# A change to a kernel

A Trainium2 kernel in raw Bass. Each change is traced through the code before it is run; then its result is given, and at the end why.

## The inputs

From the reference program:

~~~python
kernel_name = 'mk_conv_attn_hybrid_d4_conv_nchw256_r4_144818'
~~~

The reference program's inputs, by name, type and shape:

~~~text
x: float32 [8, 64, 16, 16]
L0_conv_Wg: float32 [32, 64]
L0_conv_bg: float32 [32]
L0_conv_Wt: float32 [32, 64]
L0_conv_bt: float32 [32]
L0_conv_Wp: float32 [32, 64]
L0_conv_bp: float32 [32]
L0_conv_Ww: float32 [64, 32]
L0_conv_bw: float32 [64]
L0_conv_gamma: float32 [64]
L0_conv_beta: float32 [64]
L1_conv_w3: float32 [64, 64, 3, 3]
L1_conv_w1: float32 [64, 64, 1, 1]
L1_conv_b11: float32 [64]
L1_conv_b12: float32 [64]
L1_conv_b13: float32 [64]
L1_conv_b21: float32 [64]
L1_conv_b22: float32 [64]
L1_conv_b23: float32 [64]
L1_conv_g1: float32 [64]
L1_conv_be1: float32 [64]
L1_conv_m1: float32 [64]
L1_conv_v1: float32 [64]
L1_conv_g2: float32 [64]
L1_conv_be2: float32 [64]
L1_conv_m2: float32 [64]
L1_conv_v2: float32 [64]
L1_conv_a1: float32 [64]
L1_conv_a2: float32 [64]
L2_attn_Wq: float32 [64, 512]
L2_attn_Wk: float32 [64, 512]
L2_attn_Wv: float32 [64, 512]
L2_attn_Wu: float32 [512, 64]
L2_attn_bu: float32 [64]
L2_ffn_gate_w: float32 [64, 8]
L2_ffn_gate_b: float32 [8]
L2_ffn_W1: float32 [8, 64, 128]
L2_ffn_b1: float32 [8, 128]
L2_ffn_W2: float32 [8, 128, 64]
L2_ffn_b2: float32 [8, 64]
L3_attn_W_Q: float32 [64, 64]
L3_attn_W_V: float32 [64, 64]
L3_attn_W_O: float32 [64, 64]
L3_ffn_gate_w: float32 [64, 16]
L3_ffn_gate_b: float32 [16]
L3_ffn_w1: float32 [16, 64, 128]
L3_ffn_w2: float32 [16, 64, 128]
L3_ffn_w3: float32 [16, 128, 64]
~~~

## The kernel

This version passes the check below. Parts that the changes do not touch are left out, as marked.

~~~python
from contextlib import ExitStack
import math
import numpy as np
import concourse.bass as bass
from concourse import mybir
F32 = mybir.dt.float32
F32R = mybir.dt.float32r
BF16 = mybir.dt.bfloat16
ALU = mybir.AluOpType
ACT = mybir.ActivationFunctionType
AX = mybir.AxisListType
P = 128
B, C, IMG = 8, 64, 16
N = IMG * IMG
G, J, U = 2, B // 2, N // P
TILES = B * U
TOK = B * N
IC = 32
POOLED = N // 4
HEADS = 8
EXP2, EXP3, HID = 8, 16, 128
# ... lines 22 to 27 stand in the diff
LEVELS = 3
THETA = 10000.0
PAD = IMG + 2
EPS_BN, EPS_LN, EPS_VAR, EPS_L2 = 1e-5, 1e-5, 1e-6, 1e-8
PAIRS = G * HEADS // 2
NEWTON = (J - 1) * PAIRS
SPLIT_A_ROUND = EXP3 // (J - 1)
# ... lines 35 to 48 left out
    low = (10 * C * np.finfo(np.float32).eps) ** 2 / C
    scales = []
    for _ in range(NEWTON):
        scale = 2.0 / (1.0 + max(low, 1e-2)) if low < 0.9 else 1.0
        scales.append(scale)
        low = min(scale * v * (2.0 - scale * v) for v in (low, 1.0))
# ... lines 55 to 59 left out
        at, w = CO[name]
# ... lines 61 to 65 left out
    half = C // 2
# ... lines 67 to 93 left out
    count = np.zeros((N, 9), np.float32)
    count[:, :NB] = np.clip(tok[:, None] - BLK * np.arange(NB)[None, :], 0, BLK)
    count[:, NB] = 1
    put("count", by_tile(count))
# ... lines 98 to 103 left out
    put("scale", by_tile(1.0 / np.sqrt(float(C)) / np.sqrt(tok + 1.0)))
    return out
def hybrid_kernel(nc, io, out):
    ctx = ExitStack()
    with ctx:
# ... lines 109 to 111 left out
        def S(name):
            if name not in sems:
                sems[name] = ctx.enter_context(nc.semaphore(name))
            return sems[name]
# ... lines 116 to 122 left out
        ident = con("ident")
        x0 = sb("x0", [P, J * N])
        def over(at, name, shape, dt=F32):
# ... lines 126 to 153 left out
        f_both = sb("f_both", [P, 2, TILES, POOLED])
# ... lines 155 to 157 left out
        f_prob = sb("f_prob", [P, TILES, POOLED])
# ... lines 159 to 162 left out
        x1 = sb("x1", [P, J * N])
# ... lines 164 to 169 left out
        va_vb = sb("va_vb", [P, 2 * J * N])
        va, vb = va_vb[:, 0:J * N], va_vb[:, J * N:2 * J * N]
        prob = va_vb[:].rearrange("p (k u n) -> p k u n", k=4, u=U)
        r1 = sb("r1", [P, J * N])
        x2 = sb("x2", [P, J * N])
        T = sb("T", [P, TILES, C])
        ln6 = sb("ln6", [P, TILES, 6])
        lnc = sb("lnc", [P, 8, TILES])
        xn = sb("xn", [P, TILES, C])
        XS = sb("XS", [P, TILES * P], F32R)
# ... lines 180 to 199 left out
        nsX = sb("nsX", [P, 3, C])
# ... lines 201 to 204 left out
        zeros = sb("zeros", [P, HID])
        ones64 = sb("ones64", [C, P])
        eyedup = sb("eyedup", [C, P])
        gw2 = sb("gw2", [P, EXP2])
        gb2 = sb("gb2", [P, EXP2])
        gw3 = sb("gw3", [P, EXP3])
        gb3 = sb("gb3", [P, EXP3])
        logit = sb("logit", [P, TILES, EXP3])
        top8 = sb("top8", [P, TILES, 8])
        gexp = x2[:, TILES * EXP3:2 * TILES * EXP3].rearrange("p (t e) -> p t e", e=EXP3)
        gsel = x2[:, 0:TILES * EXP3].rearrange("p (t e) -> p t e", e=EXP3)
        gates = sb("gates", [P, TILES, C])
        gcol = sb("gcol", [P, 2, TILES])
# ... lines 218 to 223 left out
        gates_row2 = nc.dram_tensor("gates_row2", [EXP2, TOK], F32, kind="Internal").ap()
        gates_row3 = nc.dram_tensor("gates_row3", [EXP3, TOK], F32, kind="Internal").ap()
        gT = over(at_folded, "gT", [P, 8, P])
        hid_al = over(at_folded + 4 * 2 * HEADS * C, "hid_al", [P, 2, CHUNK])
# ... lines 228 to 233 stand in the diff
        hid += [a[:, k * CHUNK:(k + 1) * CHUNK] for a in (theta_qk, probT_rot) for k in range(4)]
        act_out = wy[:].rearrange("p (a n) -> p a n", a=2)
# ... lines 236 to 259 left out
        ps = ctx.enter_context(nc.psum_tensor("ps", [P, 8, 512], F32))
        def banks(a, b):
            return ps[:, a:b, :].rearrange("p a n -> p (a n)")
        def upto(eng, name, j, a_round, more):
            if isinstance(j, int) and j * a_round + more <= 0:
# ... lines 265 to 273 stand in the diff
                if in_loop:
                    in_loop(j)
                for k in range(2, 2 + PAIRS):
# ... lines 277 to 282 stand in the diff
                done[0] += 1
                ins.then_inc(S(name), 1)
# ... lines 285 to 290 stand in the diff
                act.activation(tiles_of(stack, p, odd)[h], ps[h, bank, 0:2 * P].rearrange("p (t n) -> p t n", n=P),
                               ACT.Copy).then_inc(S(signal), 1)
# ... lines 293 to 299 stand in the diff
        def tiles_of(stack, p, odd):
            return stack[:, p * CHUNK:(p + 1) * CHUNK].rearrange("p (t o n) -> p t o n", o=2, n=P)[:, :, odd, :]
        @block.sync
        def _(sp):
            def load(dst, src, name):
                sp.dma_start(dst, src).then_inc(S(name), 16)
# ... lines 306 to 330 left out
            sp.wait_ge(S("b2_zeroed"), 1)
# ... lines 332 to 335 left out
            load(out3[:], io["f3_out"].rearrange("(e p) n -> p e n", p=P), "out_loaded")
            sp.wait_ge(S("folded"), 2)
            sp.wait_ge(S("wsign_ready"), 4)
# ... lines 339 to 358 stand in the diff
                sp.dma_start(out[:, s], yfin[:, s]).then_inc(S("stored"), 16)
            sp.wait_ge(S("stored"), 32)
        def split_weights(gp, hl, raw, experts, loaded, high, split):
            gp.wait_ge(S(loaded), 16)
            for k, e in enumerate(experts):
                gp.tensor_copy(hl[:, 0, e], raw[:, e]).then_inc(S(high), 1)
                gp.wait_ge(S(high), k + 1)
# ... lines 366 to 372 stand in the diff
            return (q // 2 + 4) % 8
        def projected(half, pair=None):
# ... lines 375 to 395 left out
        def attention_pool(gp):
# ... lines 397 to 411 left out
            def step(j, k, there):
                in_loop = not isinstance(j, int)
                if in_loop:
                    newton_z(j, k - 2)
                i = k - 4
                so_far = j * SPLIT_A_ROUND + i if in_loop else EXP3 - 1
                expert = bass.ds(so_far, 1) if in_loop else slice(so_far, so_far + 1)
                splits = (in_loop and 0 <= i < SPLIT_A_ROUND) or (not in_loop and j == J - 1 and k == 2)
                if there(k + 1):
                    scale_rows(j, 2 * k + 2)
                    if splits:
                        split_high_of(expert)
                        gp.wait_ge(S("w3_high"), so_far + 1)
                    scale_rows(j, 2 * k + 3)
                    if splits:
                        split_low_of(expert)
# ... lines 428 to 431 left out
        def _(gp):
            gp.memset(phi[:], 0.0).then_inc(S("blocks_zeroed"), 1)
            gp.memset(gw[:], 0.0).then_inc(S("blocks_zeroed"), 1)
# ... lines 435 to 442 stand in the diff
            gp.wait_ge(S("attn_loaded"), 80)
# ... lines 444 to 463 stand in the diff
        def stream_half(b):
# ... lines 465 to 489 stand in the diff
            dst = pT[:, n % 4].rearrange("p u n -> p (u n)")
            src = ps[:, 3 + n % 2, :]
            if n % 2 == 0:
                eng.activation(dst, src, ACT.Copy).then_inc(S("pT_even"), 1)
            else:
                eng.tensor_copy(dst, src).then_inc(S("pT_odd"), 1)
        def attention_act(act):
# ... lines 497 to 501 left out
            def exponentials(j, n):
                upto(act, "max_ready", j, 2 * PAIRS, n + 1)
                upto(act, "p_turned", j, 2 * PAIRS, n - 3)
                for u in range(U):
                    ins = act.activation(prob[:, n % 4, u, :], ps[:, 1 + n % 2, u * N:(u + 1) * N], ACT.Exp,
# ... lines 507 to 516 left out
            def step(j, k, there):
                if there(k + 2):
                    key_high(j, k + 2)
                if there(k + 1):
                    exponentials(j, 2 * k + 2)
                if there(k):
                    transposed_copy(act, j, 2 * k)
                if k % 4 == 3 and there(k + 1):
                    value_copy(j, (k + 1) // 4, 0)
                if k % 4 == 0 and there(k):
                    value_copy(j, k // 4, 1)
                if there(k + 1):
# ... lines 529 to 535 stand in the diff
            for p in range(2):
# ... lines 537 to 582 left out
            act.activation(T[:, 0:8, :].rearrange("p t c -> p (t c)"), ps[:, 4, :],
# ... lines 584 to 592 stand in the diff
                act.activation(hid[kk % RING], ps[:, kk % 4, :], ACT.Gelu,
                               bias=out2[:, e, C:C + 1]).then_inc(S("f2_act"), 1)
            def silu(kk):
                act.wait_ge(S("f3_h_ready"), kk + 1)
                if kk >= 2:
                    act.wait_ge(S("f3_glu"), kk - 1)
# ... lines 599 to 612 stand in the diff
                    for a in range(2):
                        ins = act.activation(
                            QK[:, a, 8 * half + 4 * pair:8 * half + 4 * pair + 4].rearrange("p (b g) h c -> p b g (h c)", g=2),
                            projected(half, pair)[:, :, :, a * C:(a + 1) * C], ACT.Copy)
                    ins.then_inc(S("qk_evac"), 1)
# ... lines 618 to 622 left out
            act.activation(n2[:, 1, :], n2[:, 0, :], ACT.Sqrt).then_inc(S("norm_ready"), 1)
            act.wait_ge(S("qk8_ready"), 1)
            both = ps[:, 0, 0:B * NB].rearrange("p (b n) -> p b n", n=NB)
            act.activation(q8[:], both[0:C],
                           ACT.Copy).then_inc(S("qk8_evac"), 1)
            act.activation(k8[:], both[C:P],
                           ACT.Copy).then_inc(S("qk8_evac"), 1)
            act.wait_ge(S("F8_ready"), 1)
            act.activation(F8[:], ps[0:NB, 1, 0:64], ACT.Copy).then_inc(S("F8_evac"), 1)
            act.wait_ge(S("a_var_ready"), 1)
            act.activation(s9[:, 3], s9[:, 2], ACT.Sqrt).then_inc(S("a_std_ready"), 1)
            act.wait_ge(S("z_ready"), 1)
# ... lines 635 to 642 stand in the diff
            act.activation(yfin[:, 0:512], ps[:, 6, :], ACT.Copy).then_inc(S("out_ready_act"), 1)
# ... lines 644 to 678 stand in the diff
                upto(pe, "kl_ready", j, PAIRS, k)
# ... lines 680 to 738 left out
            def newton_b():
# ... lines 740 to 745 stand in the diff
                    scores(j, 2 * k + 2)
                if in_loop:
                    upto(pe, "nsx_ready", j, PAIRS, k)
                if there(k + 2):
                    keys(j, k + 2)
                if in_loop:
                    newton_a()
                if there(k):
                    turn(j, 2 * k)
                if there(k + 1):
                    scores(j, 2 * k + 3)
                if k % 4 == 3 and there(k + 1):
                    value(j, (k + 1) // 4, 0)
                if k % 4 == 0 and there(k):
                    value(j, k // 4, 1)
                if k % 4 == 1 and there(k - 2):
# ... lines 762 to 767 stand in the diff
                    newton_b()
                if there(k - 1):
                    products(j, k - 1)
            pe.wait_ge(S("fold_split"), 3)
# ... lines 772 to 778 stand in the diff
                pe.matmul(ps[C * (c % 2):C * (c % 2) + C, 6 + c // 2, t * P:(t + 1) * P], T[:, q, :], ident,
                          start=(t == 0), stop=False, skip_group_check=True)
        def sums_of(c):
# ... lines 782 to 788 stand in the diff
                    mm = pe.matmul(ps[:, kk % 4, :], w2hl[:, s, e], XS[:, c * CHUNK:(c + 1) * CHUNK],
# ... lines 790 to 826 stand in the diff
        def ffn3_pe(pe):
            def hidden(kk):
                e, c = kk // CHUNKS, kk % CHUNKS
                if kk >= 3:
                    pe.wait_ge(S("f3_glu"), kk - 2)
                for w in range(2):
                    for s in range(2):
                        mm = pe.matmul(ps[:, 2 * (kk % 3) + w, :], w3hl[:, s, e, w * HID:(w + 1) * HID],
                                       XS[:, c * CHUNK:(c + 1) * CHUNK], start=(s == 0), stop=(s == 1))
                mm.then_inc(S("f3_h_ready"), 1)
            def output(kk):
                e, c = kk // CHUNKS, kk % CHUNKS
                half, bank = sums_of(c)
                pe.wait_ge(S("f3_hid_ready"), kk + 1)
                pe.matmul(ps[half, bank, :], out3[:, e, :], hid[kk % RING], start=False,
                          stop=False, skip_group_check=True).then_inc(S("f3_out_chunk"), 1)
# ... lines 843 to 850 stand in the diff
            for k in range(0, CHUNKS * EXP3, GROUP):
                for kk in range(k, k + GROUP):
                    output(kk)
                for kk in range(k + RING, k + RING + GROUP):
                    if kk < CHUNKS * EXP3:
                        hidden(kk)
        def l3_pe(pe):
# ... lines 858 to 864 stand in the diff
                if q % 2 == 1:
# ... lines 866 to 909 left out
        def _(pe):
# ... lines 911 to 980 left out
            for p in range(2):
                pe.wait_ge(S("x2_ready"), p + 1)
                for t in range(4 * p, 4 * p + 4):
                    mm = pe.transpose(ps[:, 4 + p, (t % 4) * P:(t % 4 + 1) * P],
                                      x2[:, t * P:(t + 1) * P], ident)
# ... lines 986 to 998 stand in the diff
                for t in range(CT):
# ... lines 1000 to 1011 stand in the diff
                z = projected(half)
                cos = con("cos").rearrange("p (u g c) -> p u g c", u=U, g=G)
                for u in range(U):
                    for a, dst in ((0, m_a), (1, m_d)):
                        ins = tt(by_round(dst, half).rearrange("p j (u g c) -> p j u g c", u=U, g=G)[:, :, u],
# ... lines 1017 to 1117 left out
        def _(dve):
            step = step_of(dve, "dve_step")
            tt, ts, stt = dve.tensor_tensor, dve.tensor_scalar, dve.scalar_tensor_tensor
            def wide(c, n=C, t=TILES):
                return c.unsqueeze(2).broadcast_to([P, t, n])
# ... lines 1123 to 1231 left out
            def query_or_key(part, h):
                return qkvw[:, part, 0:P].rearrange("p (a h c) -> p a h c", a=2, h=2)[:, :, h, :]
            def split_projections():
                dve.wait_ge(S("vo_done"), 1)
                dve.wait_ge(S("l3_loaded"), 48)
                for high, low, raw in ((query_or_key(0, 0), query_or_key(1, 0), wq3[:].rearrange("p (a c) -> p a c", a=2)),
                                       (qkvw[:, 0, P:192], qkvw[:, 1, P:192], ps[:, 7, 0:C])):
                    step(dve.tensor_copy(high, raw))
                    tt(low, raw, high.bitcast(F32), ALU.subtract).then_inc(S("qkvw_ready"), 2)
            split_projections()
# ... lines 1242 to 1291 stand in the diff
                dve.wait_ge(S("ln_low"), 1 if isinstance(j, int) else 4)
                src = XS[:].bitcast(F32).rearrange("p (j u g n) -> p j u g n", j=J, u=U, g=G)
                at = j + m // 2
                at = slice(at, at + 1) if isinstance(at, int) else bass.ds(at, 1)
                dve.tensor_copy(xcur[:, m % 2, :].rearrange("p (u n) -> p u n", u=U).unsqueeze(1),
                                src[:, at, :, m % 2, :]).then_inc(S("xcur_ready"), 1)
# ... lines 1298 to 1333 left out
            def attention_step(j, k, there):
# ... lines 1335 to 1351 left out
                    transposed_copy(dve, j, 2 * k + 1)
                if there(k + 1):
# ... lines 1354 to 1383 stand in the diff
                    dve.wait_ge(S("f3_out_chunk"), kk - RING + 1)
                tt(hid[kk % RING], ps[:, 2 * (kk % 3) + 1, :], act_out[:, kk % 2, :], ALU.mult).then_inc(S("f3_glu"), 1)
            dve.wait_ge(S("f3_out_chunk"), CHUNKS * EXP3)
            dve.tensor_copy(yfin[:, 512:1024], ps[:, 7, :]).then_inc(S("out_ready_vec"), 1)
def kernel(**inputs):
# ... lines 1389 to 1393 left out
    def rows(v):
# ... lines 1395 to 1397 left out
    nothing = np.zeros(IC, np.float32)
# ... lines 1399 to 1457 left out
~~~

## The check

Each version is built for the chip and then run in the instruction-level simulator with its race detector on. The run must end, and the outputs must be finite and agree with the reference within bounds. A version can fail by a data race, a semaphore race, a deadlock, NaN or inf, wrong values, a read of memory that it has not written, or a refusal by the build. The simulator fills memory that was never written with NaN and refuses most reads of bytes that still belong to an earlier tile.

## Change 1, to the kernel above

~~~diff
--- before.py
+++ after.py
@@ -22,6 +22,12 @@
 CHUNK = 512
 CHUNKS = TOK // CHUNK
 RING, GROUP = 16, 8
+NORMS = [(0, 1, 2, 3), (0, 1, 2), (3,), (0, 1, 2, 3), (0, 1, 2, 3)]
+WHOLE = [0, 3, 4]
+def chunks_before(n):
+    return sum(len(c) for c in NORMS[:n])
+def tiles_of_norm(n):
+    return slice(NORMS[n][0] * (CHUNK // P), (NORMS[n][-1] + 1) * (CHUNK // P))
 CT = CHUNK // P
 BLK = 32
 NB = N // BLK
@@ -228,6 +234,9 @@
         hid_g = over(at_folded + 4 * 4 * HEADS * C, "hid_g", [P, 2, CHUNK])
         gate_rows = [pT[:].rearrange("p k u n -> p (k u n)"), vproj[:].rearrange("p g u n -> p (g u n)"),
                      over(at_keys, "gate_row_keys", [P, TOK])[:]]
+        row_blocks = [a[:, k * CHUNK:(k + 1) * CHUNK] for a, n in (
+            (f_both[:].rearrange("p a t c -> p (a t c)"), 4), (f_prob[:].rearrange("p t c -> p (t c)"), 2), (r1, 2), (x1, 2),
+            (va_vb, 4), (gate_rows[0], 4), (gate_rows[1], 4), (gate_rows[2], 4)) for k in range(n)]
         hid_more = sb("hid_more", [P, 2, CHUNK])
         hid = [hid_al[:, 0, :], hid_al[:, 1, :], hid_g[:, 0, :], hid_g[:, 1, :],
                x0[:, 0:CHUNK], x0[:, CHUNK:2 * CHUNK], hid_more[:, 0, :], hid_more[:, 1, :]]
@@ -265,9 +274,12 @@
                 return
             eng.wait_ge(S(name), j * a_round + more)
         def gate_slot(which, e):
-            so_far = sum(f % 3 == e % 3 for f in range(EXP2)) if which == 3 else 0
-            return e % 3, so_far + e // 3 + 1
-        def attention_steps(eng, step, in_loop=None):
+            return e % 3, e // 3 + 1
+        def early_row(e, c):
+            return row_blocks[len(NORMS[1]) * e + c]
+        def late_row(e):
+            return row_blocks[e]
+        def attention_steps(eng, step, in_loop=None, behind=lambda k: None):
             for k in range(-2, 2):
                 step(0, k, lambda pair: pair >= 0)
             with eng.Fori(0, J - 1) as j:
@@ -277,6 +289,7 @@
                     step(j, k, lambda pair: True)
             for k in range(2, 2 + PAIRS):
                 step(J - 1, k, lambda pair: pair < PAIRS)
+                behind(k)
         def step_of(eng, name):
             done = [0]
             def step(ins):
@@ -285,6 +298,8 @@
                 eng.wait_ge(S(name), done[0])
             return step
         block = ctx.enter_context(nc.Block())
+        early_chunks = [(e, c) for e in range(EXP2) for c in NORMS[1]]
+        first_experts = early_chunks + [(e, c) for e in range(EXP2) for c in NORMS[2]]
         def split_high(act, stack, bank, p, signal):
             for odd in range(2):
                 h = slice(C * odd, C * odd + C)
@@ -293,7 +308,7 @@
         def split_low(dve, stack, bank, p, high, so_far, signal):
             for odd in range(2):
                 h, o = slice(C * odd, C * odd + C), slice(C * (1 - odd), C * (1 - odd) + C)
-                dve.wait_ge(S(high), so_far + 2 * p + odd + 1)
+                dve.wait_ge(S(high), 2 * so_far + odd + 1)
                 ins = dve.tensor_tensor(tiles_of(stack, p, odd)[o], ps[h, bank, 0:2 * P].rearrange("p (t n) -> p t n", n=P),
                                         tiles_of(stack, p, odd)[h].bitcast(F32), ALU.subtract)
             ins.then_inc(S(signal), 1)
@@ -339,20 +354,36 @@
             sp.wait_ge(S("f_shifted"), 2)
             sp.wait_ge(S("wy_ready"), 2)
             load(w3raw[:], io["f3_in"].rearrange("(e p) n -> p e n", p=P)[:, :, 0:2 * HID], "w3_loaded")
-            for which, experts, rows in ((2, EXP2, gates_row2), (3, EXP3, gates_row3)):
-                sp.wait_ge(S("gT_ready"), 2 * (which - 1))
+            def store_gates(rows, experts, pairs, so_far):
                 for o in range(2):
-                    sp.dma_start(rows.rearrange("e (q o n) -> o e q n", o=2, n=P)[o],
-                                 gT[C * o:C * o + experts]).then_inc(S("gates_stored"), 16)
-                sp.wait_ge(S("gates_stored"), 32 * (which - 1))
-                for e in range(experts):
-                    slot, _ = gate_slot(which, e)
-                    if e >= 3:
-                        sp.wait_ge(S(f"f{which}_hid_ready"), CHUNKS * (e - 2))
-                    for half in range(2):
-                        at = slice(half * TOK // 2, (half + 1) * TOK // 2)
-                        sp.dma_start(gate_rows[slot][:, at], rows[e:e + 1, at].broadcast_to([P, TOK // 2])).then_inc(
-                            S(f"gate_row{slot}_{half}"), 16)
+                    sp.dma_start(rows.rearrange("e (q o n) -> o e q n", o=2, n=P)[o][:, pairs],
+                                 gT[C * o:C * o + experts, pairs]).then_inc(S("gates_stored"), 16)
+                sp.wait_ge(S("gates_stored"), so_far + 32)
+            def first_row(dst, e, c, signal):
+                at = slice(c * CHUNK, (c + 1) * CHUNK)
+                sp.dma_start(dst, gates_row2[e:e + 1, at].broadcast_to([P, CHUNK])).then_inc(S(signal), 16)
+            sp.wait_ge(S("gT_ready"), 2)
+            store_gates(gates_row2, EXP2, slice(0, 6), 0)
+            for e in range(EXP2):
+                if e == 3:
+                    sp.wait_ge(S("pv_done"), PAIRS + J * PAIRS)
+                for c in NORMS[1]:
+                    first_row(early_row(e, c), e, c, f"first_gates{e}")
+            sp.wait_ge(S("gT_ready"), 3)
+            store_gates(gates_row2, EXP2, slice(6, 8), 32)
+            for e in range(EXP2):
+                sp.wait_ge(S("f2_hid_ready"), len(NORMS[1]) * (e // 3 + 1))
+                first_row(late_row(e), e, NORMS[2][0], f"first_gates{e}")
+            sp.wait_ge(S("gT_ready"), 5)
+            store_gates(gates_row3, EXP3, slice(0, 8), 64)
+            for e in range(EXP3):
+                slot, _ = gate_slot(3, e)
+                if e >= 3:
+                    sp.wait_ge(S("f3_hid_ready"), CHUNKS * (e - 2))
+                for half in range(2):
+                    at = slice(half * TOK // 2, (half + 1) * TOK // 2)
+                    sp.dma_start(gate_rows[slot][:, at], gates_row3[e:e + 1, at].broadcast_to([P, TOK // 2])).then_inc(
+                        S(f"first_gates{2 * slot + half}"), 16)
             for half in range(2):
                 sp.wait_ge(S(("out_ready_act", "out_ready_vec")[half]), 1)
                 s = slice(half * 512, (half + 1) * 512)
@@ -366,7 +397,7 @@
                 gp.tensor_tensor(hl[:, 1, e], raw[:, e], hl[:, 0, e].bitcast(F32),
                                  ALU.subtract).then_inc(S(split), 1)
         def ln_pool(gp, n):
-            gp.wait_ge(S("ln_mean"), n + 1)
+            gp.wait_ge(S("ln_mean"), WHOLE.index(n) + 1)
             gp.tensor_tensor(xn[:, 8:16], T[:, 8:16], lnc[:, 1, 8:16].unsqueeze(2).broadcast_to([P, 8, C]),
                              ALU.subtract).then_inc(S("ln_centred"), 1)
         def projection_bank(q):
@@ -435,8 +466,6 @@
             gp.memset(sgn[:], 0.0).then_inc(S("pads_zeroed"), 1)
             gp.memset(w3s[:], 0.0).then_inc(S("pads_zeroed"), 1)
             gp.memset(w1s[:], 0.0).then_inc(S("pads_zeroed"), 1)
-            gp.memset(zeros[:], 0.0).then_inc(S("zeros_ready"), 1)
-            gp.wait_ge(S("zeros_ready"), 1)
             gp.memset(ones64[:], 1.0).then_inc(S("ones_ready"), 1)
             gp.memset(b2two[:], 0.0).then_inc(S("b2_zeroed"), 1)
             gp.memset(gates[:], 0.0).then_inc(S("gates_zeroed"), 1)
@@ -444,20 +473,19 @@
             gp.wait_ge(S("f_prob_ready"), 2)
             split_weights(gp, w2hl, w2raw, [slice(0, EXP2)], "w2_loaded", "w2_high", "w2_split")
             ln_pool(gp, 0)
-            gp.wait_ge(S("ln_normalised"), 4)
+            gp.wait_ge(S("ln_normalised"), chunks_before(1))
             for u in range(2):
                 t8 = T[:, 8 * u:8 * u + 8, :]
                 gp.tensor_tensor(t8, t8, bu[:].unsqueeze(1).broadcast_to([P, 8, C]),
                                  ALU.add).then_inc(S("t_biased"), 1)
             attention_pool(gp)
-            ln_pool(gp, 1)
-            ln_pool(gp, 2)
+            ln_pool(gp, 3)
             l3_pool(gp)
-            ln_pool(gp, 3)
+            ln_pool(gp, 4)
             for kk in range(CHUNKS * EXP3):
                 e, c = kk // CHUNKS, kk % CHUNKS
                 slot, filled = gate_slot(3, e)
-                gp.wait_ge(S(f"gate_row{slot}_{c // 2}"), 16 * filled)
+                gp.wait_ge(S(f"first_gates{2 * slot + c // 2}"), 16 * (len(NORMS[1]) + 1 + filled))
                 gp.wait_ge(S("f3_glu"), kk + 1)
                 gp.tensor_tensor(hid[kk % RING], hid[kk % RING], gate_rows[slot][:, c * CHUNK:(c + 1) * CHUNK],
                                  ALU.mult).then_inc(S("f3_hid_ready"), 1)
@@ -465,25 +493,29 @@
             return T[:, 8 * b:8 * b + 8, :].rearrange("p (h i) c -> p i h c", h=2)
         def turned_half(b):
             return ps[:, b, :].rearrange("p (i h c) -> p i h c", i=4, h=2)
-        def ln_act(act, n, table_after=None):
+        def ln_root(act, n, table_after=None):
+            tiles = tiles_of_norm(n)
             act.wait_ge(S("ln_var"), n + 1)
-            act.activation(lnc[:, 6, :], lnc[:, 5, :], ACT.Sqrt).then_inc(S("ln_std"), 1)
+            act.activation(lnc[:, 6, tiles], lnc[:, 5, tiles], ACT.Sqrt).then_inc(S("ln_std"), 1)
             if table_after:
                 act.preload_act_table(table_after)
-            for p in range(4):
-                act.wait_ge(S("ln_transposed"), 4 * n + p + 1)
-                split_high(act, XS, p, p, "ln_high")
-        def gate_act(act, n, first_chunks):
-            experts = (EXP2, EXP3)[n]
-            act.wait_ge(S("gate_shifted"), n + 1)
-            act.activation(gexp[:, :, 0:experts], logit[:, :, 0:experts],
+        def ln_highs(act, n, bank, which):
+            for i in which:
+                act.wait_ge(S("ln_transposed"), chunks_before(n) + i + 1)
+                split_high(act, XS, bank(i), NORMS[n][i], "ln_high")
+        def ln_act(act, n, table_after=None):
+            ln_root(act, n, table_after)
+            ln_highs(act, n, lambda i: i, range(4))
+        def gate_exp(act, g, experts, tiles, table_after=None):
+            act.wait_ge(S("gate_shifted"), g + 1)
+            act.activation(gexp[:, tiles, 0:experts], logit[:, tiles, 0:experts],
                            ACT.Exp).then_inc(S("gate_exp"), 1)
-            act.preload_act_table((ACT.Gelu, ACT.Silu)[n])
-            first_chunks()
-            for b in range(2):
-                act.wait_ge(S("gates_transposed"), 2 * n + b + 1)
-                act.activation(gT[:, 4 * b:4 * b + 4].rearrange("p q n -> p (q n)"), ps[:, 4 + b, :],
-                               ACT.Copy).then_inc(S("gT_ready"), 1)
+            if table_after:
+                act.preload_act_table(table_after)
+        def turned_gates(act, pairs, bank, so_far):
+            act.wait_ge(S("gates_transposed"), so_far + 1)
+            act.activation(gT[:, pairs].rearrange("p q n -> p (q n)"), ps[:, bank, 0:P * (pairs.stop - pairs.start)],
+                           ACT.Copy).then_inc(S("gT_ready"), 1)
         def transposed_copy(eng, j, n):
             upto(eng, "p_turned", j, 2 * PAIRS, n + 1)
             upto(eng, "pv_done", j, PAIRS, PAIRS + n // 2 - 1)
@@ -529,7 +561,14 @@
                     exponentials(j, 2 * k + 3)
                 if k % 4 == 0 and there(k - 1):
                     out_copy(j, k // 4 - 1)
-            attention_steps(act, step)
+            def behind(k):
+                if k == 3:
+                    ln_root(act, 1, ACT.Exp)
+                if k in (5, 6, 7):
+                    ln_highs(act, 1, lambda i: 6, (k - 5,))
+                if k == 9:
+                    gate_exp(act, 0, EXP2, tiles_of_norm(1))
+            attention_steps(act, step, behind=behind)
         @block.scalar
         def _(act):
             act.wait_ge(S("vec_loaded"), 16)
@@ -584,9 +623,8 @@
                            ACT.Copy).then_inc(S("T_act"), 1)
             ln_act(act, 0, ACT.Exp)
             attention_act(act)
-            ln_act(act, 1, ACT.Exp)
             def gelu(kk):
-                e = kk // CHUNKS
+                e, _ = first_experts[kk]
                 act.wait_ge(S("f2_h_ready"), kk + 1)
                 if kk >= RING:
                     act.wait_ge(S("f2_out_chunk"), kk - RING + 1)
@@ -599,14 +637,25 @@
                 act.activation(act_out[:, kk % 2, :], ps[:, 2 * (kk % 3), :],
                                ACT.Silu).then_inc(S("f3_act"), 1)
             act.wait_ge(S("out_loaded"), 64)
-            gate_act(act, 0, lambda: [gelu(kk) for kk in range(4)])
-            for kk in range(4, CHUNKS * EXP2):
+            turned_gates(act, slice(0, 4), 4, 0)
+            turned_gates(act, slice(4, 6), 6, 1)
+            ln_root(act, 2, ACT.Gelu)
+            for kk in range(2):
+                gelu(kk)
+            ln_highs(act, 2, lambda i: 4, (0,))
+            for kk in range(2, 8):
+                gelu(kk)
+            gate_exp(act, 1, EXP2, tiles_of_norm(2), ACT.Gelu)
+            for kk in range(8, 12):
+                gelu(kk)
+            turned_gates(act, slice(6, 8), 4, 2)
+            for kk in range(12, CHUNKS * EXP2):
                 gelu(kk)
             act.wait_ge(S("f2_out_chunk"), CHUNKS * EXP2 - 2)
             act.activation(sums[:, 0, :], ps[:, 6, :], ACT.Copy).then_inc(S("f2_sum_act"), 1)
             act.wait_ge(S("f2_turned"), 1)
             act.activation(stream_half(0), turned_half(0), ACT.Copy).then_inc(S("T_act"), 2)
-            ln_act(act, 2)
+            ln_act(act, 3)
             for half in range(2):
                 for pair in range(2):
                     act.wait_ge(S("qkv_ready"), 4 * half + 2 * pair + 2)
@@ -635,8 +684,12 @@
             act.activation(e9[:], z9[:], ACT.Exp).then_inc(S("e9_ready"), 1)
             act.wait_ge(S("p8T_ready"), 1)
             act.activation(p8T[:], ps[:, 4, 0:P], ACT.Copy).then_inc(S("p8T_evac"), 1)
-            ln_act(act, 3, ACT.Exp)
-            gate_act(act, 1, lambda: [silu(kk) for kk in range(2)])
+            ln_act(act, 4, ACT.Exp)
+            gate_exp(act, 2, EXP3, slice(0, TILES), ACT.Silu)
+            for kk in range(2):
+                silu(kk)
+            turned_gates(act, slice(0, 4), 4, 3)
+            turned_gates(act, slice(4, 8), 5, 4)
             for kk in range(2, CHUNKS * EXP3):
                 silu(kk)
             act.wait_ge(S("f3_out_chunk"), CHUNKS * EXP3 - 2)
@@ -644,35 +697,32 @@
         def keep_clock(pe, bank, products):
             for _ in range(products):
                 pe.matmul(ps[:, bank, :], w3s[:, 0, :], sgn2[:, 0:512], start=True, stop=True)
+        def ln_turn(pe, n, i, bank):
+            pe.wait_ge(S("ln_normalised"), chunks_before(n) + i + 1)
+            for t in range(2):
+                q = CT * NORMS[n][i] + 2 * t
+                mm = pe.transpose(ps[:, bank, t * P:(t + 1) * P],
+                                  xn[:, q:q + 2].rearrange("p t c -> p (t c)"), ident)
+            mm.then_inc(S("ln_transposed"), 1)
         def ln_pe(pe, n):
             for p in range(4):
-                pe.wait_ge(S("ln_normalised"), 4 * n + p + 1)
-                for t in range(2):
-                    q = CT * p + 2 * t
-                    mm = pe.transpose(ps[:, p, t * P:(t + 1) * P],
-                                      xn[:, q:q + 2].rearrange("p t c -> p (t c)"), ident)
-                mm.then_inc(S("ln_transposed"), 1)
-        def gate_pe(pe, n):
-            experts, weight = ((EXP2, gw2), (EXP3, gw3))[n]
+                ln_turn(pe, n, p, p)
+        def gate_products(pe, n, tiles, bank, experts, weight):
             pe.wait_ge(S("gate_loaded"), 64)
-            for q in range(TILES):
-                if q % 4 == 0:
-                    pe.wait_ge(S("ln_low"), 4 * (2 * n + 1) + q // 4 + 1)
+            for q in tiles:
+                if q % CT == 0:
+                    pe.wait_ge(S("ln_low"), chunks_before(n) + NORMS[n].index(q // CT) + 1)
                 for h in range(2):
                     tokens = slice(q * P + h * C, q * P + (h + 1) * C)
-                    mm = pe.matmul(ps[h * C:(h + 1) * C, 4 + q // 8, (q % 8) * experts:(q % 8 + 1) * experts],
+                    at = (q - tiles[0]) * experts
+                    mm = pe.matmul(ps[h * C:(h + 1) * C, bank, at:at + experts],
                                    XS[:, tokens].bitcast(F32), weight[:], start=True, stop=True)
-                if q % 8 == 7:
-                    mm.then_inc(S("gate_logits"), 1)
-        def gates_pe(pe, n):
-            pe.wait_ge(S("gates_ready"), n + 1)
-            for p in range(4):
-                for t in range(2):
-                    q = CT * p + 2 * t
-                    mm = pe.transpose(ps[:, 4 + p // 2, (p % 2) * 2 * P + t * P:(p % 2) * 2 * P + (t + 1) * P],
-                                      gates[:, q:q + 2].rearrange("p t c -> p (t c)"), ident)
-                if p % 2 == 1:
-                    mm.then_inc(S("gates_transposed"), 1)
+            mm.then_inc(S("gate_logits"), 1)
+        def gates_turn(pe, pairs, bank):
+            for t in pairs:
+                at = (t - pairs[0]) * P
+                mm = pe.transpose(ps[:, bank, at:at + P], gates[:, 2 * t:2 * t + 2].rearrange("p t c -> p (t c)"), ident)
+            mm.then_inc(S("gates_transposed"), 1)
         def attention_pe(pe):
             def keys(j, k):
                 upto(pe, "xcur_ready", j, G, k // 4 + 1)
@@ -740,6 +790,19 @@
                 pe.matmul(ps[:, 6, 3 * C:4 * C], as_weights(nsX[:, 0:2, :]), nsY[:, 0, :], start=True, stop=True)
                 pe.matmul(ps[:, 6, C:3 * C], as_weights(nsY[:]), as_weights(nsX[:, 0:2, :]), start=True,
                           stop=True).then_inc(S("ns_xy"), 1)
+            def between(k):
+                if k == 2:
+                    pe.wait_ge(S("nsx_ready"), NEWTON + 2)
+                    pe.matmul(ps[:, 6, 0:C], eyedup[:], nsX[0:C, 0, :], start=True, stop=True).then_inc(S("pinv_done"), 1)
+                if k in (5, 6, 7):
+                    if k == 5:
+                        pe.wait_ge(S("qkvw_ready"), 6)
+                    else:
+                        pe.wait_ge(S("ln_low"), chunks_before(1) + k - 5)
+                    ln_turn(pe, 1, k - 5, 6)
+            def behind(k):
+                if k == 8:
+                    gate_products(pe, 1, range(0, 12), 6, EXP2, gw2)
             def step(j, k, there):
                 in_loop = not isinstance(j, int)
                 if there(k + 1):
@@ -762,6 +825,8 @@
                     turn_out(j, k // 4 - 1, there)
                 if in_loop:
                     upto(pe, "nsy_ready", j, PAIRS, k)
+                if not in_loop and j == J - 1:
+                    between(k)
                 if there(k):
                     turn(j, 2 * k + 1)
                 if in_loop:
@@ -772,7 +837,7 @@
             pe.wait_ge(S("nsx_ready"), 2)
             pe.sem_inc(S("pv_done"), PAIRS)
             pe.sem_inc(S("out_turned"), G)
-            attention_steps(pe, step)
+            attention_steps(pe, step, behind=behind)
         def start_sums(pe):
             for q in range(TILES):
                 c, t = q // CT, q % CT
@@ -782,7 +847,7 @@
             return slice(C * (c % 2), C * (c % 2) + C), 6 + c // 2
         def ffn2_pe(pe):
             def hidden(kk):
-                e, c = kk // CHUNKS, kk % CHUNKS
+                e, c = first_experts[kk]
                 if kk >= 4:
                     pe.wait_ge(S("f2_act"), kk - 3)
                 for s in range(2):
@@ -790,37 +855,46 @@
                                    start=(s == 0), stop=(s == 1))
                 mm.then_inc(S("f2_h_ready"), 1)
             def output(kk):
-                e, c = kk // CHUNKS, kk % CHUNKS
+                e, c = first_experts[kk]
                 half, bank = sums_of(c)
                 pe.wait_ge(S("f2_hid_ready"), kk + 1)
                 pe.matmul(ps[half, bank, :], out2[:, e, 0:C], hid[kk % RING], start=False,
                           stop=False, skip_group_check=True).then_inc(S("f2_out_chunk"), 1)
-            pe.wait_ge(S("w2_split"), 1)
-            pe.wait_ge(S("out_loaded"), 64)
-            for kk in range(4):
-                hidden(kk)
-            gates_pe(pe, 0)
-            for kk in range(4, RING):
-                hidden(kk)
-            def biases():
-                pe.wait_ge(S("out_loaded"), 64)
-                pe.wait_ge(S("gT_ready"), 2)
+            def biases(chunks, so_far):
                 for o in range(2):
                     if o == 1:
-                        pe.wait_ge(S("b2_even_done"), 1)
+                        pe.wait_ge(S("b2_even_done"), so_far + 1)
                     h = slice(C * o, C * o + C)
-                    for c in range(CHUNKS):
+                    for c in chunks:
                         half, bank = sums_of(c)
                         mm = pe.matmul(ps[half, bank, :].rearrange("p (t o n) -> p t o n", o=2, n=P)[:, :, o, :],
                                        b2two[h, :], gT[h, 2 * c:2 * c + 2, :], start=False, stop=False,
                                        skip_group_check=True)
                     if o == 0:
                         mm.then_inc(S("b2_even_done"), 1)
+            pe.wait_ge(S("w2_split"), 1)
+            pe.wait_ge(S("out_loaded"), 64)
+            for kk in range(4):
+                hidden(kk)
+            pe.wait_ge(S("gT_ready"), 1)
+            ln_turn(pe, 2, 0, 4)
+            pe.wait_ge(S("gT_ready"), 2)
+            start_sums(pe)
+            for kk in range(4, 8):
+                hidden(kk)
+            gate_products(pe, 2, range(12, 16), 5, EXP2, gw2)
+            biases(NORMS[1], 0)
+            for kk in range(8, RING):
+                hidden(kk)
             for k in range(0, CHUNKS * EXP2, GROUP):
                 for kk in range(k, k + GROUP):
                     output(kk)
-                    if kk == 3:
-                        biases()
+                    if kk == 1:
+                        pe.wait_ge(S("gates_ready"), 2)
+                        gates_turn(pe, range(6, 8), 4)
+                if k + RING == len(early_chunks):
+                    pe.wait_ge(S("gT_ready"), 3)
+                    biases(NORMS[2], 1)
                 for kk in range(k + RING, k + RING + GROUP):
                     if kk < CHUNKS * EXP2:
                         hidden(kk)
@@ -843,8 +917,10 @@
             pe.wait_ge(S("w3_split"), EXP3)
             for kk in range(2):
                 hidden(kk)
-            gates_pe(pe, 1)
-            pe.wait_ge(S("gT_ready"), 4)
+            pe.wait_ge(S("gates_ready"), 3)
+            gates_turn(pe, range(0, 4), 4)
+            gates_turn(pe, range(4, 8), 5)
+            pe.wait_ge(S("gT_ready"), 5)
             for kk in range(2, RING):
                 hidden(kk)
             pe.wait_ge(S("out_loaded"), 64)
@@ -858,7 +934,7 @@
             pe.wait_ge(S("qkvw_ready"), 6)
             for q in range(TILES):
                 if q % CT == 0:
-                    pe.wait_ge(S("ln_low"), 8 + q // CT + 1)
+                    pe.wait_ge(S("ln_low"), chunks_before(3) + q // CT + 1)
                 for part in range(2):
                     mm = pe.matmul(ps[:, projection_bank(q), (q % 2) * 192:(q % 2 + 1) * 192], XS[:, q * P:(q + 1) * P],
                                    qkvw[:, part, :], start=(part == 0), stop=(part == 1))
@@ -986,13 +1062,10 @@
                 mm.then_inc(S("x2_transposed"), 1)
             ln_pe(pe, 0)
             attention_pe(pe)
-            pe.wait_ge(S("nsx_ready"), NEWTON + 2)
-            pe.matmul(ps[:, 6, 0:C], eyedup[:], nsX[0:C, 0, :], start=True, stop=True).then_inc(S("pinv_done"), 1)
+            pe.wait_ge(S("gates_ready"), 1)
+            gates_turn(pe, range(0, 4), 4)
+            gates_turn(pe, range(4, 6), 6)
             pe.wait_ge(S("stream_added"), G + G * J)
-            pe.wait_ge(S("qkvw_ready"), 6)
-            start_sums(pe)
-            ln_pe(pe, 1)
-            gate_pe(pe, 0)
             ffn2_pe(pe)
             for b, done in enumerate(("f2_sum_act", "f2_sum_vec")):
                 pe.wait_ge(S(done), 1)
@@ -1000,12 +1073,13 @@
                     mm = pe.transpose(ps[:, b, t * P:(t + 1) * P], sums[:, b, t * P:(t + 1) * P], ident)
                 mm.then_inc(S("f2_turned"), 1)
             keep_clock(pe, 3, 20)
-            ln_pe(pe, 2)
+            ln_pe(pe, 3)
             l3_pe(pe)
             pe.wait_ge(S("haar_added"), U)
             start_sums(pe)
-            ln_pe(pe, 3)
-            gate_pe(pe, 1)
+            ln_pe(pe, 4)
+            for half in range(2):
+                gate_products(pe, 4, range(8 * half, 8 * half + 8), 4 + half, EXP3, gw3)
             ffn3_pe(pe)
         def l3_vector(dve, step, tt, ts, stt):
             def cosines(half):
@@ -1242,50 +1316,71 @@
             dve.wait_ge(S("x2_transposed"), 2)
             step(dve.tensor_copy(T[:, 8:16, :].rearrange("p t c -> p (t c)"), ps[:, 5, :]))
             dve.wait_ge(S("T_act"), 1)
-            def layer_norm(n, after_first=None):
-                for q in range(TILES):
+            def stats(n):
+                for q in range(*tiles_of_norm(n).indices(TILES)):
                     ins = dve.bn_stats(ln6[:, q, :], T[:, q, :])
                 step(ins)
-                me, mo = ln6[:, :, 1], ln6[:, :, 4]
-                tt(lnc[:, 0, :], me, mo, ALU.add)
-                tt(lnc[:, 2, :], ln6[:, :, 2], ln6[:, :, 5], ALU.add)
-                step(tt(lnc[:, 1, :], me, mo, ALU.subtract))
-                step(tt(lnc[:, 3, :], lnc[:, 1, :], lnc[:, 1, :], ALU.mult))
-                ts(lnc[:, 1, :], lnc[:, 0, :], 0.5, None, ALU.mult).then_inc(S("ln_mean"), 1)
-                step(stt(lnc[:, 4, :], lnc[:, 3, :], C / 4.0, lnc[:, 2, :], ALU.mult, ALU.add))
-                ts(lnc[:, 5, :], lnc[:, 4, :], 1.0 / C, EPS_LN, ALU.mult, ALU.add).then_inc(S("ln_var"), 1)
+            def moments(n):
+                tiles = tiles_of_norm(n)
+                me, mo = ln6[:, tiles, 1], ln6[:, tiles, 4]
+                tt(lnc[:, 0, tiles], me, mo, ALU.add)
+                tt(lnc[:, 2, tiles], ln6[:, tiles, 2], ln6[:, tiles, 5], ALU.add)
+                step(tt(lnc[:, 1, tiles], me, mo, ALU.subtract))
+                step(tt(lnc[:, 3, tiles], lnc[:, 1, tiles], lnc[:, 1, tiles], ALU.mult))
+                ins = ts(lnc[:, 1, tiles], lnc[:, 0, tiles], 0.5, None, ALU.mult)
+                if n in WHOLE:
+                    ins.then_inc(S("ln_mean"), 1)
+                step(stt(lnc[:, 4, tiles], lnc[:, 3, tiles], C / 4.0, lnc[:, 2, tiles], ALU.mult, ALU.add))
+                ts(lnc[:, 5, tiles], lnc[:, 4, tiles], 1.0 / C, EPS_LN, ALU.mult, ALU.add).then_inc(S("ln_var"), 1)
+            def centre(n, chunks):
+                for p in chunks:
+                    q = slice(CT * p, CT * p + CT)
+                    ins = tt(xn[:, q], T[:, q], wide(lnc[:, 1, q], t=CT), ALU.subtract)
+                step(ins)
+            def scale(n):
+                tiles = tiles_of_norm(n)
+                dve.wait_ge(S("ln_std"), n + 1)
+                step(dve.reciprocal(lnc[:, 7, tiles], lnc[:, 6, tiles]))
+                for p in NORMS[n]:
+                    q = slice(CT * p, CT * p + CT)
+                    if p == 2 and n in WHOLE:
+                        dve.wait_ge(S("ln_centred"), WHOLE.index(n) + 1)
+                    tt(xn[:, q], xn[:, q], wide(lnc[:, 7, q], t=CT), ALU.mult).then_inc(S("ln_normalised"), 1)
+            def low(n, i, bank):
+                split_low(dve, XS, bank, NORMS[n][i], "ln_high", chunks_before(n) + i, "ln_low")
+            def layer_norm(n, after_first=None):
+                stats(n)
+                moments(n)
                 step(tt(xn[:, 0:8], T[:, 0:8], wide(lnc[:, 1, 0:8], t=8), ALU.subtract))
-                dve.wait_ge(S("ln_std"), n + 1)
-                step(dve.reciprocal(lnc[:, 7, :], lnc[:, 6, :]))
+                scale(n)
                 for p in range(4):
-                    q = slice(CT * p, CT * p + CT)
-                    if p == 2:
-                        dve.wait_ge(S("ln_centred"), n + 1)
-                    tt(xn[:, q], xn[:, q], wide(lnc[:, 7, q], t=CT), ALU.mult).then_inc(S("ln_normalised"), 1)
-                for p in range(4):
-                    split_low(dve, XS, p, p, "ln_high", 8 * n, "ln_low")
+                    low(n, p, p)
                     if p == 0 and after_first:
                         after_first()
-            def gate(n):
-                experts, gb = ((EXP2, gb2), (EXP3, gb3))[n]
+            def choose(g, experts, gb, parts):
                 dve.wait_ge(S("gate_loaded"), 64)
-                lg, ge, gs = logit[:, :, 0:experts], gexp[:, :, 0:experts], gsel[:, :, 0:experts]
-                for half in range(2):
-                    dve.wait_ge(S("gate_logits"), 2 * n + half + 1)
-                    raw = ps[:, 4 + half, 0:8 * experts].rearrange("p (t e) -> p t e", e=experts)
-                    step(tt(lg[:, 8 * half:8 * half + 8, :], raw, gb[:].unsqueeze(1).broadcast_to([P, 8, experts]),
-                            ALU.add))
-                    for q in range(8 * half, 8 * half + 8):
-                        ins = dve.max(top8[:, q, :], lg[:, q, :])
+                tiles = slice(parts[0][0].start, parts[-1][0].stop)
+                count = tiles.stop - tiles.start
+                lg, gs = logit[:, tiles, 0:experts], gsel[:, tiles, 0:experts]
+                for k, (piece, bank, so_far) in enumerate(parts):
+                    dve.wait_ge(S("gate_logits"), so_far + 1)
+                    t = piece.stop - piece.start
+                    raw = ps[:, bank, 0:t * experts].rearrange("p (t e) -> p t e", e=experts)
+                    step(tt(logit[:, piece, 0:experts], raw, gb[:].unsqueeze(1).broadcast_to([P, t, experts]), ALU.add))
+                    for q in range(piece.start, piece.stop):
+                        ins = dve.max(top8[:, q, :], logit[:, q, 0:experts])
                 step(ins)
-                step(tt(gs, lg, wide(top8[:, :, 1], experts), ALU.is_ge))
-                tt(lg, lg, wide(top8[:, :, 0], experts), ALU.subtract).then_inc(S("gate_shifted"), 1)
-                dve.wait_ge(S("gate_exp"), n + 1)
+                step(tt(gs, lg, wide(top8[:, tiles, 1], experts, count), ALU.is_ge))
+                tt(lg, lg, wide(top8[:, tiles, 0], experts, count), ALU.subtract).then_inc(S("gate_shifted"), 1)
+            def share_out(g, experts, tiles):
+                count = tiles.stop - tiles.start
+                ge, gs = gexp[:, tiles, 0:experts], gsel[:, tiles, 0:experts]
+                dve.wait_ge(S("gate_exp"), g + 1)
                 step(tt(gs, ge, gs, ALU.mult))
-                step(dve.tensor_reduce(gcol[:, 0, :], (ge, gs)[n], AX.X, ALU.add))
-                step(dve.reciprocal(gcol[:, 1, :], gcol[:, 0, :]))
+                step(dve.tensor_reduce(gcol[:, 0, tiles], (gs if experts == EXP3 else ge), AX.X, ALU.add))
+                step(dve.reciprocal(gcol[:, 1, tiles], gcol[:, 0, tiles]))
                 dve.wait_ge(S("gates_zeroed"), 1)
-                tt(gates[:, :, 0:experts], gs, wide(gcol[:, 1, :], experts),
+                tt(gates[:, tiles, 0:experts], gs, wide(gcol[:, 1, tiles], experts, count),
                    ALU.mult).then_inc(S("gates_ready"), 1)
             def tokens(j, m):
                 upto(dve, "scores_ready", j, 2 * PAIRS, 8 * m - 8)
@@ -1354,30 +1449,61 @@
                     invert_sums(j, 2 * k + 3)
             dve.sem_inc(S("stream_added"), G)
             dve.sem_inc(S("nsy_ready"), 1)
-            attention_steps(dve, attention_step, in_loop=newton_factors)
-            dve.wait_ge(S("pinv_done"), 1)
-            raw = ps[:, 6, 0:C].rearrange("p (a c) -> p a c", a=2)
-            step(dve.tensor_copy(query_or_key(0, 1), raw))
-            tt(query_or_key(1, 1), raw, query_or_key(0, 1).bitcast(F32), ALU.subtract).then_inc(S("qkvw_ready"), 2)
+            def split_pinv():
+                dve.wait_ge(S("pinv_done"), 1)
+                raw = ps[:, 6, 0:C].rearrange("p (a c) -> p a c", a=2)
+                step(dve.tensor_copy(query_or_key(0, 1), raw))
+                tt(query_or_key(1, 1), raw, query_or_key(0, 1).bitcast(F32), ALU.subtract).then_inc(S("qkvw_ready"), 2)
+            def behind(k):
+                if k == 2:
+                    split_pinv()
+                    dve.wait_ge(S("stream_added"), G + G * (J - 1))
+                    stats(1)
+                if k == 3:
+                    moments(1)
+                    centre(1, NORMS[1])
+                if k == 4:
+                    scale(1)
+                if k in (5, 6, 7):
+                    low(1, k - 5, 6)
+                if k == 9:
+                    choose(0, EXP2, gb2, [(tiles_of_norm(1), 6, 0)])
+            attention_steps(dve, attention_step, in_loop=newton_factors, behind=behind)
+            share_out(0, EXP2, tiles_of_norm(1))
             dve.wait_ge(S("stream_added"), G + G * J)
-            layer_norm(1)
-            gate(0)
-            for kk in range(CHUNKS * EXP2):
-                e, c = kk // CHUNKS, kk % CHUNKS
-                slot, filled = gate_slot(2, e)
-                dve.wait_ge(S(f"gate_row{slot}_{c // 2}"), 16 * filled)
+            def weigh(kk):
+                e, c = first_experts[kk]
+                if kk < len(early_chunks):
+                    row = early_row(e, c)
+                    dve.wait_ge(S(f"first_gates{e}"), 16 * len(NORMS[1]))
+                else:
+                    row = late_row(e)
+                    dve.wait_ge(S(f"first_gates{e}"), 16 * (len(NORMS[1]) + 1))
                 dve.wait_ge(S("f2_act"), kk + 1)
-                tt(hid[kk % RING], hid[kk % RING], gate_rows[slot][:, c * CHUNK:(c + 1) * CHUNK],
-                   ALU.mult).then_inc(S("f2_hid_ready"), 1)
+                tt(hid[kk % RING], hid[kk % RING], row, ALU.mult).then_inc(S("f2_hid_ready"), 1)
+            stats(2)
+            moments(2)
+            centre(2, NORMS[2])
+            scale(2)
+            low(2, 0, 4)
+            for kk in range(2):
+                weigh(kk)
+            choose(1, EXP2, gb2, [(tiles_of_norm(2), 5, 1)])
+            for kk in range(2, 4):
+                weigh(kk)
+            share_out(1, EXP2, tiles_of_norm(2))
+            for kk in range(4, CHUNKS * EXP2):
+                weigh(kk)
             dve.wait_ge(S("f2_out_chunk"), CHUNKS * EXP2)
             dve.tensor_copy(sums[:, 1, :], ps[:, 7, :]).then_inc(S("f2_sum_vec"), 1)
             dve.wait_ge(S("f2_turned"), 2)
             step(dve.tensor_copy(stream_half(1), turned_half(1)))
             dve.wait_ge(S("T_act"), 2)
-            layer_norm(2)
+            layer_norm(3)
             l3_vector(dve, step, tt, ts, stt)
-            layer_norm(3)
-            gate(1)
+            layer_norm(4)
+            choose(2, EXP3, gb3, [(slice(0, 8), 4, 2), (slice(8, 16), 5, 3)])
+            share_out(2, EXP3, slice(0, TILES))
             for kk in range(CHUNKS * EXP3):
                 dve.wait_ge(S("f3_act"), kk + 1)
                 if kk >= RING:
~~~

### Trace

1. The diff, in order.
 - NORMS = [4 chunks, (0,1,2), (3,), 4, 4], WHOLE = [0,3,4]; chunks_before gives 0, 4, 7, 8, 12.
 - row_blocks cuts f_both, f_prob, r1, x1, va_vb and gate_rows into 512-column blocks.
 - gate_slot loses its offset; early_row and late_row appear; attention_steps gains `behind`.
 - split_low waits on 2*so_far+odd+1.
 - SP: three stores of gT; row loads on first_gates{0..7}.
 - Pool: ln_pool order, removal of the `zeros` memset, first_gates waits.
 - ACT: ln_root, ln_highs, gate_exp, turned_gates, plus `behind` in attention.
 - PE: ln_turn, gate_products, `between` and `behind`, all using bank 6 during attention, and gates_turn; then banks 4 and 5 in ffn2.
 - DVE: the norm in pieces, choose, share_out, weigh, and `behind` for k = 2..9.

2. Sizes of row_blocks. f_both is 2*16*64 = 2048 columns (4 blocks), f_prob 1024 (2), r1 and x1 1024 each (2 each), va_vb 2048 (4), three gate rows 4 each: 26 blocks. early_row(7, 2) = 23, within range. Closed.

3. Norm counters. After norm 0, ln_high is 8 and ln_low is 4. For norm 1, i = 0, `dve.wait_ge(S(high), 2 * so_far + odd + 1)` with so_far 4 gives 9 and 10, which are split_high's next two increments. Norm 2 has so_far 7, giving 15 and 16. l3_pe waits 8 + q//CT + 1 and matches. ln_centred is 1, 2, 3 for norms 0, 3, 4 in both Pool and DVE. Closed.

4. Deadlock inside the last attention round? PAIRS = 8, so k runs 2..9.
 - PE between(2) waits nsx_ready NEWTON+2, produced by the in-loop Newton work, and signals pinv_done. DVE behind(2) waits on it after its own step 2. It brings qkvw_ready to 4 + 2 = 6, since split_projections makes two iterations of 2.
 - DVE behind(3) raises ln_var to 2; ACT behind(3) gives ln_std 2; DVE behind(4) scales and brings ln_normalised to 7.
 - PE between(5) waits qkvw_ready 6 and ln_normalised 5. ACT behind(5) and DVE behind(5) then split bank 6, giving ln_low 5. PE between(6) waits 5, between(7) waits 6.
 No edge in the printed lines points backward, so no cycle shows.

5. Is XS free for the early norm? The `p (j u g n)` view puts round j in chunk j. Norm 1 writes chunks 0..2 while round 3 needs chunk 3. DVE's earlier `tokens` copies out of XS precede its ln_normalised, and ACT writes only after ln_transposed. Closed for the printed readers.

6. Bank 6 during the last round. The successive contents are:
 - pinv at between(2), read by split_pinv; between(5) waits qkvw_ready 6. Ordered.
 - chunk 0 at k = 5; its overwrite at k = 6 waits `chunks_before(1) + k - 5` = 5. Ordered.
 - chunk 1 at k = 6; its overwrite at k = 7 waits 6. Ordered.
 - chunk 2 at k = 7, columns 0..255. ACT reads it in behind(7) through ln_highs, DVE reads it in behind(7) through `low(1, k - 5, 6)`, whose end brings ln_low to 7.
 - the next writer is PE behind(8): `gate_products(pe, 1, range(0, 12), 6, EXP2, gw2)`.
 Does that writer wait for ln_low 7 before its first write?

7. gate_products by hand, n = 1. At q = 0 the wait is `chunks_before(n) + NORMS[n].index(q // CT) + 1` = 4 + 0 + 1 = 5. The matmul writes ps[0:64, 6, 0:8] and ps[64:128, 6, 0:8]. For q = 1..3 it writes columns 8..31 with no further wait. At q = 4 the wait is 6, then columns 32..63. Only at q = 8 is it 7, for columns 64..95. PE had already met ln_low 6 in between(7), so the waits at q = 0 and q = 4 are already satisfied and hold nothing back. Columns 0..63 are exactly where chunk 2's transpose lies, which ACT and DVE may still be reading.

8. Does something else in PE step 7 or 8 order this? After between(7), PE runs turn(15). In step 8, there(8), there(9) and there(10) are false, so scores, keys and turns are skipped. `if there(k - 1): products(j, k - 1)` runs products for pair 7, which needs the pT copies of n = 14 and 15. The DVE copy of n = 15 is `transposed_copy(dve, j, 2 * k + 1)` at k = 7, inside step 7 and before behind(7). ACT's copy of n = 14 is likewise in its step 7. Those signals therefore precede the bank 6 reads. The row inversions and scalings for n = 15 happen at k = 6. Part of products and of the DVE step is left out, but no printed signal lies after low(1, 2, 6) other than ln_low 7. The step-8 turn_out condition, `k % 4 == 1`, is false. Nothing printed orders the write after the reads.

9. Consequence. The Trainium skill's PSUM page says TensorE writing a bank and quadrant while ScalarE or VectorE accesses it is a collision, and that the chip does not arbitrate. Here even the same bytes are shared. In the old code logits went to banks 4 and 5 while the transposes sat in banks 0..3, so waiting chunk by chunk was enough. With both in bank 6 it is not.

10. Norm 2 and norm 4 by comparison. Norm 2 transposes into bank 4 and its logits go to bank 5; gates_turn(6..8) on bank 4 waits gates_ready 2, after both readers. Norm 4 uses banks 0..3 against 4 and 5. Both are separate. After attention, gates_turn(4..6) into bank 6 waits gates_ready 1, after choose read the logits; start_sums waits gT_ready 2. Closed.

11. ffn2 ordering. gates_turn(6..8) waits gates_ready 2, which follows weigh(3). f2_hid_ready up to 4 needs gelu(0..3), already issued. gelu 8..11 need hidden 8..11, issued before output(0). biases(NORMS[2], 1) at k = 8 waits gT_ready 3, raised after gelu(11). b2_even_done reaches 1, then 2. No deadlock.

12. first_gates. Expert 2's early wait is 48 from three DMAs. Its late DMA on the same semaphore is issued at f2_hid_ready 3 and gT_ready 3. The latter implies weigh(3), so experts 0 and 1 have landed but expert 2 need not have. The skill's DMA page says completion is not FIFO per issuing engine, so the late increment could stand in for an early one at weigh(6). Experts 3..7 have the same weakness. Data reuse itself is guarded: blocks 0..2 after 3, blocks 3..5 after 6, blocks 6..7 after 9. This is a second fault, a possible semaphore race, later in the run.

13. In ffn3, the semaphores hold 64 before the reloads, and Pool waits 16*(4+filled) = 80 first; every earlier wait on them precedes gT_ready 5. Closed.

14. Weighing. The first fault met is in the last attention round: PE's gate logits for tiles 0..7 overwrite bank 6 with only ln_low 5 and 6 awaited, while ACT and DVE read chunk 2 there until ln_low 7. The missing edge exists on every schedule. The first_gates sharing comes later and depends on how DMA completions are treated. The forecast is a data race on PSUM bank 6.

Verdict before the run: it fails with a data race (chance of passing: 13 in 100).

### Result

The version failed with a data race.

~~~text
PsumBankConflict: PSUM bank conflict (core 0): PE WRITE(ps) and the earlier DVE READ(ps) both use PSUM bank 6, partitions 0-31, and nothing orders them: the earlier instruction is DVE instruction #405 and engine PE is only synchronized with DVE instructions through #404.
Prior Instruction I-3919 : DVE TensorTensor wait:S[ln_high]>=13 out=[dt.float32r@XS_set+132096:[[2048, 64], [256, 2], [1, 128]]] in=[dt.float32@ps_set+3072:[[4096, 64], [1, 256]], dt.float32@XS_set+1024:[[2048, 64], [256, 2], [1, 128]]] op=AluOpType.subtract 
Current Instruction I-2338 :  PE Matmult wait:S[ln_low]>=5 out=[dt.float32@ps_set+3072:[[4096, 64], [1, 8]]] in=[dt.float32@gw2_set:[[8, 128], [1, 8]], dt.float32@XS_set:[[2048, 128], [1, 64]]] start_tensor_calc=True stop_tensor_calc=True tile_size=(128, 64) tile_position=(0, 0) 
~~~

## Trying a fix

Step 7 found it: DVE #405, waiting `ln_high` 13, is `low(1, 2, 6)`'s first subtract; PE's matmul awaits only `ln_low` 5. The repair must supply `ln_low` 7 before bank 6's first logits. Step 12's sharing, from expert 2 onward, needs early rows landed before late loads.

~~~diff
--- before.py
+++ after.py
@@ -374,4 +374,5 @@
             for e in range(EXP2):
                 sp.wait_ge(S("f2_hid_ready"), len(NORMS[1]) * (e // 3 + 1))
+                sp.wait_ge(S(f"first_gates{e}"), 16 * len(NORMS[1]))
                 first_row(late_row(e), e, NORMS[2][0], f"first_gates{e}")
             sp.wait_ge(S("gT_ready"), 5)
@@ -803,4 +804,5 @@
             def behind(k):
                 if k == 8:
+                    pe.wait_ge(S("ln_low"), chunks_before(2))
                     gate_products(pe, 1, range(0, 12), 6, EXP2, gw2)
             def step(j, k, there):
~~~

`chunks_before(2)` is 7, raised by DVE after both engines have read chunk 2, and neither read needs PE's step 8, so the wait closes the conflict without a cycle. On SP, 48 is reached by three early loads already issued, so each late increment follows those that `weigh` counts. The remaining risk is a later fault the first hid, perhaps in left-out readers of the reused row blocks or of `zeros`; a pass is more likely. Chance of passing: 77 in 100.

The patched version passed the check.

The pass confirms that both waits together suffice under the check; neither hunk was tested alone, and the patched version was not run on a chip. The `ln_low` wait cures the bank conflict. It gives up the overlap of the first logits, tiles 0..7, with chunk 2's split. The SP wait adds nothing for experts 0 and 1, which `gT_ready` 3 already covers.

## Why change 1 failed

The deciding rule is the message's bank conflict, backed by the Trainium skill's PSUM page: two engines on one bank and quadrant at once collide, and the chip does not arbitrate. Before the change, logits went to banks `4 + q // 8` and transposes to banks 0..3, so the chunk-by-chunk wait was enough. A chip would be exposed to a collision error, wrong data or overwritten columns (not run).

The trace in hindsight. The forecast was right, and step 7 decided it. Two phrases are false. Step 7: columns 0..63 "are exactly where chunk 2's transpose lies"; it spans 0..255, which contains them. Step 8: no printed signal after `low(1, 2, 6)` "other than ln_low 7"; gate_shifted and gates_ready also follow, but they depend on these logits. Step 8 leaned partly on left-out lines (the waits in products); the message settles step 8. Step 12's second fault was not reached by the failing run. By the code it is real for experts 2 to 7: a late increment was ordered neither after the wait in `weigh` nor after the early increments it counts. In the patched version SP waits for 48 first, which puts it after those increments.

To carry over. When a change moves a result into a PSUM bank and quadrant that its inputs' staging uses, check that the first write is ordered after every other engine's earlier accesses there, here the last staged chunk's readers; a wait per input chunk protects the inputs, not the bank.
